# A change to a kernel

A Trainium2 kernel in raw Bass. Each change is traced through the code before it is run; then its result is given, and at the end why.

## The inputs

From the reference program:

~~~python
kernel_name = 'mk_conv_attn_hybrid_d2_conv_nchw512_r4_2d766f'
~~~

The reference program's inputs, by name, type and shape:

~~~text
x: float32 [8, 128, 16, 16]
L0_conv_w_phi: float32 [64, 128]
L0_conv_w_theta: float32 [64, 128]
L0_conv_w_g: float32 [64, 128]
L0_conv_w_mask: float32 [128, 64]
L1_attn_qkv_w: float32 [384, 128]
L1_attn_proj_w: float32 [128, 128]
L1_attn_proj_b: float32 [128]
L1_ffn_kernel: float32 [128, 128]
L1_ffn_bias: float32 [128]
L1_ffn_input_scale: float32 [1]
L1_ffn_kernel_scale: float32 [1]
L1_ffn_output_grad_scale: float32 [1]
~~~

## The kernel

This version passes the check below. Parts that the changes do not touch are left out, as marked.

~~~python
from contextlib import ExitStack
import concourse.bass as bass
from concourse import mybir
F32 = mybir.dt.float32
BF16 = mybir.dt.bfloat16
FP8 = mybir.dt.float8e4
ALU = mybir.AluOpType
ACT = mybir.ActivationFunctionType
AX = mybir.AxisListType
UNITS = 8
C = 128
HALF = 128
TOK = 2 * HALF
INTER = 64
HEADS = 8
PAIRS = HEADS // 2
D = C // HEADS
RADIUS = (4, 8)
KINDS = len(RADIUS)
QW = C // HEADS
KW = QW + 2 * RADIUS[1]
WINDOWS = TOK // QW
BANKS = 2
WB = WINDOWS // BANKS
PAD = RADIUS[1]
PADDED = PAD + TOK + PAD
SCALE = float(D) ** -0.5
NEG = -1.0e37
LN_EPS = 1e-5
E4M3_MAX = 448.0
TINY = 2.0 ** -5
ACT_HEADS = 3
def hybrid_block_kernel(nc, x, w_phi, w_theta, w_g, w_mask, qkv_w, proj_w, proj_b,
                        ffn_kernel, ffn_bias, input_scale, kernel_scale, out):
    ctx = ExitStack()
    with ctx:
        def sb(name, shape, dt=F32):
            return ctx.enter_context(nc.sbuf_tensor(name, shape, dt))
        def sem(name):
            return ctx.enter_context(nc.semaphore(name))
# ... lines 41 to 67 left out
        scale_prod = sb("scale_prod", [C, 1])
        identity = sb("identity", [C, C])
        head_mask = sb("head_mask", [C, HEADS])
        pair_mask = sb("pair_mask", [C, PAIRS])
        parity_mask = sb("parity_mask", [C, 2])
        query_sel = sb("query_sel", [QW, HEADS, QW], BF16)
        band_mask = sb("band_mask", [QW, WINDOWS, KINDS, KW], BF16)
        minus_half = sb("minus_half", [HALF, 2])
        ln_eps = sb("ln_eps", [HALF, 2])
        t_all = sb("t_all", [HALF, UNITS, TOK])
        tb_all = sb("tb_all", [HALF, UNITS, TOK])
        out_all = sb("out_all", [C, UNITS, TOK])
        x_cur = sb("x_cur", [C, TOK])
# ... lines 81 to 84 left out
        e_sb = sb("e_sb", [HALF, HALF])
        g_sb = sb("g_sb", [HALF, TOK])
# ... lines 87 to 89 left out
        rstd1 = sb("rstd1", [HALF, 2])
        z_sb = sb("z_sb", [HALF, TOK])
        zt_sb = sb("zt_sb", [C, TOK])
        qt_sb = sb("qt_sb", [C, TOK])
        q_bd = sb("q_bd", [C, WINDOWS, HEADS, QW])
        k_pad = sb("k_pad", [C, PADDED])
        v_pad = sb("v_pad", [C, PADDED])
        v_win = sb("v_win", [C, WINDOWS, 32])
        v_bd = sb("v_bd", [C, WINDOWS, C])
        row_max = sb("row_max", [C, BANKS, WB, KINDS])
        row_sum = sb("row_sum", [C, BANKS, WB, KINDS])
        row_inv = sb("row_inv", [C, BANKS, WB, KINDS])
        diff = sb("diff", [C, BANKS, WB, KINDS, KW])
        expd = sb("expd", [C, BANKS, WB, KINDS, KW])
        prob2 = sb("prob2", [C, BANKS, WB, KINDS, KW])
        prob = sb("prob", [C, BANKS, WB, KW])
        prob_t = sb("prob_t", [C, BANKS, WB, 32])
        att_even = sb("att_even", [C, WINDOWS, QW])
        att_t = sb("att_t", [C, WINDOWS, QW])
        t2_sb = sb("t2_sb", [HALF, TOK])
# ... lines 110 to 120 left out
        bank = [ctx.enter_context(nc.psum_tensor(f"bank{i}", [128, 512], F32)) for i in range(8)]
        ps_u, ps_attn, ps_zt = bank[0][:, 0:TOK], bank[0][:, 0:HALF], bank[0][:, 0:TOK]
        ps_g, ps_t = bank[1][:, 0:TOK], bank[1][:, 0:TOK]
        ps_q, ps_k = bank[2][:, 0:TOK], bank[2][:, TOK:2 * TOK]
        ps_v = bank[3][:, 0:TOK]
        ps_scores = [bank[4 + g][:, :] for g in range(BANKS)]
        ps_pv, ps_z2t, ps_t2t = bank[6][:, :], bank[6][:, 0:TOK], bank[6][:, TOK:2 * TOK]
        ps_proj, ps_ffn = bank[7][:, 0:TOK], bank[7][:, 0:TOK]
        bilinear_in, gmask_in, qkv_in, proj_in = sem("bilinear_in"), sem("gmask_in"), sem("qkv_in"), sem("proj_in")
        ffn_in = sem("ffn_in")
        pool_const = sem("pool_const")
        identity_made, masks_made, heads_made, zeros_made = (
            sem("identity_made"), sem("masks_made"), sem("heads_made"), sem("zeros_made"))
        weight_mm, weight_done = sem("weight_mm"), sem("weight_done")
        quant_step, parity_made, kernel_done = sem("quant_step"), sem("parity_made"), sem("kernel_done")
        x_in = sem("x_in")
        u_mm, u_done = sem("u_mm"), sem("u_done")
        attn_mm, g_mm = sem("attn_mm"), sem("g_mm")
        nmax_done, e_done, inv_done, g_done = sem("nmax_done"), sem("e_done"), sem("inv_done"), sem("g_done")
        t_mm, t_kept = sem("t_mm"), sem("t_kept")
        stats1, aggr1, var1, rstd1_done = sem("stats1"), sem("aggr1"), sem("var1"), sem("rstd1_done")
        z_done, zt_mm, zt_done = sem("z_done"), sem("zt_mm"), sem("zt_done")
        qkv_mm, k_done, v_done, q_done = sem("qkv_mm"), sem("k_done"), sem("v_done"), sem("q_done")
        qbd_act, qbd_dve, vwin_done, vbd_done = sem("qbd_act"), sem("qbd_dve"), sem("vwin_done"), sem("vbd_done")
        tb_done = sem("tb_done")
        scores_mm = [sem(f"scores_mm{g}") for g in range(BANKS)]
        max_done = [sem(f"max_done{g}") for g in range(BANKS)]
        diff_done = [sem(f"diff_done{g}") for g in range(BANKS)]
        exp_done = [sem(f"exp_done{g}") for g in range(BANKS)]
        sum_done = [sem(f"sum_done{g}") for g in range(BANKS)]
        rinv_done = [sem(f"rinv_done{g}") for g in range(BANKS)]
        scaled = [sem(f"scaled{g}") for g in range(BANKS)]
        prob_done = [sem(f"prob_done{g}") for g in range(BANKS)]
        probt_done = [sem(f"probt_done{g}") for g in range(BANKS)]
        pv_mm, even_done, att_done = sem("pv_mm"), sem("even_done"), sem("att_done")
# ... lines 156 to 160 left out
        def wait(engine, s, units):
            if not (isinstance(units, int) and units <= 0):
                engine.wait_ge(s, units)
        def part(engine):
            engine.wait_ge(zeros_made, 1)
        def pipeline(engine, step):
            for k in range(3):
                step(k, True, k >= 1, k >= 2)
            with engine.Fori(3, UNITS) as k:
                step(k, True, True, True)
            step(UNITS, False, True, True)
            step(UNITS + 1, False, False, True)
        block = ctx.enter_context(nc.Block())
        @block.sync
        def _(sp):
            sp.dma_start(x_cur[:, :], x[0]).then_inc(x_in, 16)
            sp.dma_start(g_w[:, :], w_g).then_inc(gmask_in, 16)
            sp.dma_start(mask_w[:, :], w_mask).then_inc(gmask_in, 16)
            sp.dma_start(qkv_rows[:, :, :], qkv_w.rearrange("(t o) c -> o t c", t=3)).then_inc(qkv_in, 16)
            def load(u):
                sp.wait_ge(t_mm, u)
                sp.dma_start(x_cur[:, :], x[u]).then_inc(x_in, 16)
            def store(u):
                sp.wait_ge(out_done, u + 1)
                sp.dma_start(out[u], out_all[:, u, :]).then_inc(out_sent, 16)
            load(1)
            load(2)
            with sp.Fori(3, UNITS) as u:
                load(u)
                store(u - 3)
            for u in range(UNITS - 3, UNITS):
                store(u)
            sp.wait_ge(out_sent, 16 * UNITS)
        @block.tensor
        def _(pe):
            mm = nc.tensor.matmul
            pe.wait_ge(bilinear_in, 32)
            mm(bank[0][:, 0:C], theta_w[:, :], phi_w[:, :], start=True, stop=True).then_inc(weight_mm, 1)
            pe.wait_ge(identity_made, 1)
            pe.wait_ge(gmask_in, 32)
            nc.tensor.transpose(bank[1][0:INTER, 0:C], mask_w[:, :], identity[:, :]).then_inc(weight_mm, 1)
            pe.wait_ge(qkv_in, 16)
            for i in range(3):
                nc.tensor.transpose(bank[3][:, i * C:(i + 1) * C], qkv_rows[:, i, :], identity[:, :]).then_inc(weight_mm, 1)
            pe.wait_ge(proj_in, 32)
            nc.tensor.transpose(bank[3][:, 3 * C:4 * C], proj_rows[:, :], identity[:, :]).then_inc(weight_mm, 1)
            pe.wait_ge(weight_done, 2)
            mm(bank[2][:, 0:C], g_w[:, :], mask_wt[:, :], start=True, stop=True).then_inc(weight_mm, 1)
            pe.wait_ge(weight_done, 5)
            pe.wait_ge(masks_made, 1)
            pe.wait_ge(zeros_made, 1)
            def halves(s):
                return slice(s * HALF, (s + 1) * HALF)
            def apply_bilinear(u):
                pe.wait_ge(x_in, 16 * (u + 1))
                mm(ps_u, bilinear_t[:, :], x_cur[:, :], start=True, stop=True).then_inc(u_mm, 1)
            def attention_and_g(u):
                wait(pe, u_done, u + 1)
                for s in range(2):
                    last = mm(ps_attn, x_cur[:, halves(s)], u_sb[:, halves(s)], start=(s == 0), stop=(s == 1))
                last.then_inc(attn_mm, 1)
                for s in range(2):
                    last = mm(ps_g[:, halves(s)], x_cur[:, halves(s)], gmask_t[:, :], start=True, stop=True)
                last.then_inc(g_mm, 1)
            def mix_tokens(u):
                wait(pe, e_done, u + 1)
                wait(pe, g_done, u + 1)
                mm(ps_t, e_sb[:, :], g_sb[:, :], start=True, stop=False)
                for s in range(2):
                    last = mm(ps_t[:, halves(s)], x_cur[:, halves(s)], identity[:, :], start=False, stop=(s == 1))
                last.then_inc(t_mm, 1)
            def turn_z(u):
                wait(pe, z_done, u + 1)
                for s in range(2):
                    last = nc.tensor.transpose(ps_zt[:, halves(s)], z_sb[:, halves(s)], identity[:, :])
                last.then_inc(zt_mm, 1)
            def project_qkv(u):
                wait(pe, zt_done, u + 1)
                wait(pe, v_done, u)
                for i, o in ((1, ps_k), (2, ps_v), (0, ps_q)):
                    last = mm(o, qkv_t[:, i, :], zt_sb[:, :], start=True, stop=True)
                last.then_inc(qkv_mm, 1)
            def scores(u, g):
                if g == 0:
                    wait(pe, qbd_act, u + 1)
                    wait(pe, qbd_dve, u + 1)
                    wait(pe, k_done, u + 1)
                wait(pe, diff_done[g], u)
                mm(ps_scores[g], query_sel[:, :, :].rearrange("p h q -> p (h q)"),
                   band_mask[:, g * WB:(g + 1) * WB, :, :].rearrange("p w k n -> p (w k n)"),
                   start=True, stop=False)
                for w in range(g * WB, (g + 1) * WB):
                    o = ps_scores[g].rearrange("p (w n) -> p w n", w=WB)[:, w - g * WB, :]
                    keys = k_pad[:, w * QW:w * QW + KW].unsqueeze(1).to_broadcast([C, KINDS, KW])
                    last = mm(o, q_bd[:, w, :, :].rearrange("p h q -> p (h q)"), keys,
                              start=False, stop=(w == (g + 1) * WB - 1))
                last.then_inc(scores_mm[g], 1)
            def weigh_values(u):
                wait(pe, vbd_done, u + 1)
                for g in range(BANKS):
                    wait(pe, probt_done[g], u + 1)
                    for w in range(WB):
                        at = g * WB + w
                        last = mm(ps_pv[:, at * 32:(at + 1) * 32], v_bd[:, at, :], prob_t[:, g, w, :],
                                  start=True, stop=True)
                last.then_inc(pv_mm, 1)
            def project(u):
                wait(pe, att_done, u + 1)
                a = att_t[:, :, :].rearrange("p w q -> p (w q)")
                for s in range(2):
                    last = mm(ps_proj[:, halves(s)], a[:, halves(s)], proj_t[:, :], start=True, stop=True)
                last.then_inc(proj_mm, 1)
            def turn_back(u):
                wait(pe, z2_done, u + 1)
                for s in range(2):
                    nc.tensor.transpose(ps_z2t[:, halves(s)], z2_sb[:, halves(s)], identity[:, :])
                for s in range(2):
                    last = nc.tensor.transpose(ps_t2t[:, halves(s)], t2_sb[:, halves(s)], identity[:, :])
                last.then_inc(z2t_mm, 1)
            def feed_forward(u):
                part(pe)
                if isinstance(u, int) and u == 0:
                    pe.wait_ge(kernel_done, 3)
                wait(pe, yhalf_done, u + 1)
                wait(pe, tiny8_done, u + 1)
                mm(ps_ffn, kq_twice[:, :], y_half8[:, :], start=True, stop=False)
                mm(ps_ffn, kq[:, :], y_tiny8[:, :], start=False, stop=False)
                mm(ps_ffn, kq_minus[:, :], y_tinyhalf8[:, :], start=False, stop=True).then_inc(ffn_mm, 1)
            def step(k, a, b, c):
                if a:
                    apply_bilinear(k)
                if b:
                    scores(k - 1, 0)
                if a:
                    attention_and_g(k)
                if b:
                    scores(k - 1, 1)
                if c:
                    weigh_values(k - 2)
                if a:
                    mix_tokens(k)
                if c:
                    project(k - 2)
                if a:
                    turn_z(k)
                if c:
                    turn_back(k - 2)
                if a:
                    project_qkv(k)
                if c:
                    feed_forward(k - 2)
            pipeline(pe, step)
        @block.scalar
        def _(act):
            act.dma_start(theta_w[:, :], w_theta).then_inc(bilinear_in, 16)
            act.dma_start(phi_w[:, :], w_phi).then_inc(bilinear_in, 16)
            act.dma_start(proj_rows[:, :], proj_w).then_inc(proj_in, 16)
            act.dma_start(proj_bias[:, :], proj_b.unsqueeze(0).to_broadcast([HALF, C])).then_inc(proj_in, 16)
            act.dma_start(ffn_k[:, :], ffn_kernel).then_inc(ffn_in, 16)
            act.dma_start(bias_raw[:, :], ffn_bias.unsqueeze(1)).then_inc(ffn_in, 16)
            act.dma_start(scales[:, 0:1], input_scale.unsqueeze(0).to_broadcast([C, 1])).then_inc(ffn_in, 16)
            act.dma_start(scales[:, 1:2], kernel_scale.unsqueeze(0).to_broadcast([C, 1])).then_inc(ffn_in, 16)
            nc.scalar.preload_act_table(ACT.Exp)
            act.wait_ge(weight_mm, 1)
            nc.scalar.copy(bilinear_t[:, :], bank[0][:, 0:C]).then_inc(weight_done, 1)
            act.wait_ge(weight_mm, 2)
            nc.scalar.copy(mask_wt[:, :], bank[1][0:INTER, 0:C]).then_inc(weight_done, 1)
            act.wait_ge(weight_mm, 6)
            nc.scalar.copy(qkv_t[:, :, :].rearrange("p t c -> p (t c)"), bank[3][:, 0:3 * C]).then_inc(weight_done, 1)
            nc.scalar.copy(proj_t[:, :], bank[3][:, 3 * C:4 * C]).then_inc(weight_done, 1)
            act.wait_ge(weight_mm, 7)
            nc.scalar.copy(gmask_t[:, :], bank[2][:, 0:C]).then_inc(weight_done, 1)
            act.wait_ge(heads_made, 1)
            act.wait_ge(parity_made, 1)
            def copy_u(u):
                wait(act, u_mm, u + 1)
                wait(act, attn_mm, u)
                nc.scalar.copy(u_sb[:, :], ps_u).then_inc(u_done, 1)
            def column_exp(u):
                wait(act, nmax_done, u + 1)
                wait(act, t_mm, u)
                nc.scalar.activation(e_sb[:, :], ps_attn, ACT.Exp, bias=col_nmax[:, 0:1], scale=1.0,
                                     accum_out=col_sum[:, 0:1]).then_inc(e_done, 1)
            def scale_g(u):
                wait(act, g_mm, u + 1)
                wait(act, inv_done, u + 1)
                nc.scalar.activation(g_sb[:, :], ps_g, ACT.Copy, scale=col_inv[:, 0:1]).then_inc(g_done, 1)
            def keep_t(u):
                wait(act, t_mm, u + 1)
                nc.scalar.copy(t_all[:, u, :], ps_t).then_inc(t_kept, 1)
            def copy_zt(u):
                wait(act, zt_mm, u + 1)
                nc.scalar.copy(zt_sb[:, :], ps_zt).then_inc(zt_done, 1)
            def copy_qkv(u):
                wait(act, qkv_mm, u + 1)
                wait(act, scores_mm[1], u)
                nc.scalar.copy(k_pad[:, PAD:PAD + TOK], ps_k).then_inc(k_done, 1)
                wait(act, qbd_dve, u)
                nc.scalar.copy(qt_sb[:, :], ps_q).then_inc(q_done, 1)
                for h in range(ACT_HEADS):
                    last = nc.scalar.activation(q_bd[:, :, h, :], ps_q.rearrange("p (w q) -> p w q", q=QW),
                                                ACT.Copy, scale=head_mask[:, h:h + 1])
                last.then_inc(qbd_act, 1)
                wait(act, vwin_done, u)
                nc.scalar.mul(v_pad[:, PAD:PAD + TOK], ps_v, 1.0 / KINDS).then_inc(v_done, 1)
            def band_exp(u, g):
                wait(act, diff_done[g], u + 1)
                wait(act, scaled[g], u)
                wait(act, sum_done[g], u)
                nc.scalar.activation(expd[:, g].rearrange("p w k n -> p (w k n)"),
                                     diff[:, g].rearrange("p w k n -> p (w k n)"),
                                     ACT.Exp, scale=SCALE).then_inc(exp_done[g], 1)
            def pick_even(u):
                wait(act, pv_mm, u + 1)
                wait(act, att_done, u)
                nc.scalar.activation(att_even[:, :, :],
                                     ps_pv.rearrange("p (w e q) -> p w e q", e=2, q=QW)[:, :, 0, :],
                                     ACT.Copy, scale=parity_mask[:, 0:1]).then_inc(even_done, 1)
            def spread_values(u):
                wait(act, vwin_done, u + 1)
                wait(act, pv_mm, u)
                for i in range(PAIRS):
                    last = nc.scalar.activation(v_bd[:, :, 32 * i:32 * (i + 1)], v_win[:, :, :], ACT.Copy,
                                                scale=pair_mask[:, i:i + 1])
                last.then_inc(vbd_done, 1)
            def add_bias(u):
                if isinstance(u, int) and u == 0:
                    act.wait_ge(quant_step, 2)
                wait(act, z2t_mm, u + 1)
                wait(act, y_done, u + 1)
                wait(act, out_done, u)
                nc.scalar.activation(t2b[:, :], ps_t2t, ACT.Identity, bias=bias_col[:, 0:1],
                                     scale=1.0).then_inc(t2b_done, 1)
            def tiny_to_fp8(u):
                part(act)
                wait(act, ytiny_done, u + 1)
                wait(act, ffn_mm, u)
                nc.scalar.activation(y_tiny8[:, :], y_tiny[:, :], ACT.Copy, saturate=False)
                nc.scalar.activation(y_tinyhalf8[:, :], y_tiny[:, :], ACT.Copy, scale=0.5,
                                     saturate=False).then_inc(tiny8_done, 1)
            def step(k, a, b, c):
                if a:
                    copy_u(k)
                if b:
                    band_exp(k - 1, 0)
                if a:
                    column_exp(k)
                    scale_g(k)
                if b:
                    band_exp(k - 1, 1)
                if c:
                    pick_even(k - 2)
                if a:
                    keep_t(k)
                if b:
                    spread_values(k - 1)
                if a:
                    copy_zt(k)
                if c:
                    add_bias(k - 2)
                    tiny_to_fp8(k - 2)
                if a:
                    copy_qkv(k)
            pipeline(act, step)
        @block.vector
        def _(dve):
            v = nc.vector
            dve.wait_ge(heads_made, 1)
            v.tensor_reduce(parity_mask[:, :], head_mask[:, :].rearrange("p (i e) -> p e i", e=2),
                            AX.X, ALU.add).then_inc(parity_made, 1)
            def quantise_kernel():
                dve.wait_ge(ffn_in, 64)
# ... lines 433 to 435 left out
                v.reciprocal(scale_inv[:, :], scales[:, :]).then_inc(quant_step, 1)
                v.tensor_tensor(scale_prod[:, :], scales[:, 0:1], scales[:, 1:2], ALU.mult).then_inc(quant_step, 1)
                dve.wait_ge(quant_step, 4)
                v.tensor_scalar(ffn_ks[:, :], ffn_k[:, :], scale_inv[:, 1:2], E4M3_MAX, ALU.mult, ALU.min).then_inc(quant_step, 1)
                dve.wait_ge(quant_step, 5)
                v.tensor_scalar(k_half8[:, :], ffn_ks[:, :], -E4M3_MAX, 0.5, ALU.max, ALU.mult, saturate=False).then_inc(quant_step, 1)
                v.tensor_scalar(ffn_kc[:, :], ffn_ks[:, :], TINY, -TINY, ALU.min, ALU.max).then_inc(quant_step, 1)
                dve.wait_ge(quant_step, 7)
                v.tensor_scalar(k_tiny8[:, :], ffn_kc[:, :], 1.0, None, ALU.mult, saturate=False).then_inc(quant_step, 1)
# ... lines 445 to 455 left out
            def halves(s):
                return slice(s * HALF, (s + 1) * HALF)
            def column_max(u):
                wait(dve, attn_mm, u + 1)
                v.tensor_reduce(col_nmax[:, :], ps_attn, AX.X, ALU.max, negate=True).then_inc(nmax_done, 1)
            def column_inverse(u):
                wait(dve, e_done, u + 1)
                wait(dve, g_done, u)
                v.reciprocal(col_inv[:, :], col_sum[:, :]).then_inc(inv_done, 1)
            def stats_first(u):
                wait(dve, t_kept, u + 1)
                v.bn_stats(st1[:, 0, :], t_all[:, u, halves(0)])
                v.bn_stats(st1[:, 1, :], t_all[:, u, halves(1)]).then_inc(stats1, 1)
                part(dve)
                wait(dve, stats1, u + 1)
                v.bn_aggr(mv1[:, 0, :], st1[:, 0, :])
                v.bn_aggr(mv1[:, 1, :], st1[:, 1, :]).then_inc(aggr1, 1)
            def norm_first(u):
                wait(dve, rstd1_done, u + 1)
                wait(dve, zt_mm, u)
                for s in range(2):
                    last = v.tensor_scalar(z_sb[:, halves(s)], t_all[:, u, halves(s)], mv1[:, s, 0:1],
                                           rstd1[:, s:s + 1], ALU.subtract, ALU.mult)
                last.then_inc(z_done, 1)
            def spread_heads(u):
                wait(dve, q_done, u + 1)
                wait(dve, scores_mm[1], u)
                for h in range(ACT_HEADS, HEADS):
                    last = v.tensor_scalar(q_bd[:, :, h, :], qt_sb[:, :].rearrange("p (w q) -> p w q", q=QW),
                                           head_mask[:, h:h + 1], None, ALU.mult)
                last.then_inc(qbd_dve, 1)
            def window_values(u):
                wait(dve, v_done, u + 1)
                wait(dve, vbd_done, u)
                windows = bass.AP(v_pad, 0, [[PADDED, C], [QW, WINDOWS], [1, KW]])
                v.transpose(v_win[:, :, :], windows).then_inc(vwin_done, 1)
            def subtract_max(u, g):
                wait(dve, scores_mm[g], u + 1)
                s = ps_scores[g].rearrange("p (w k n) -> p w k n", w=WB, k=KINDS)
                v.tensor_reduce(row_max[:, g], s, AX.X, ALU.max).then_inc(max_done[g], 1)
                wait(dve, max_done[g], u + 1)
                wait(dve, exp_done[g], u)
                v.tensor_tensor(diff[:, g], s, row_max[:, g].unsqueeze(3).to_broadcast([C, WB, KINDS, KW]),
                                ALU.subtract).then_inc(diff_done[g], 1)
            def row_sums(u, g):
                wait(dve, exp_done[g], u + 1)
                v.tensor_reduce(row_sum[:, g], expd[:, g], AX.X, ALU.add).then_inc(sum_done[g], 1)
                wait(dve, sum_done[g], u + 1)
                wait(dve, scaled[g], u)
                v.reciprocal(row_inv[:, g], row_sum[:, g]).then_inc(rinv_done[g], 1)
            def turn_probs(u, g):
                wait(dve, prob_done[g], u + 1)
                wait(dve, pv_mm, u)
                v.transpose(prob_t[:, g].rearrange("p w n -> p (w n)"),
                            prob[:, g].rearrange("p w n -> p (w n)")).then_inc(probt_done[g], 1)
            def pick_odd(u):
                wait(dve, even_done, u + 1)
                wait(dve, proj_mm, u)
                v.scalar_tensor_tensor(att_t[:, :, :], ps_pv.rearrange("p (w e q) -> p w e q", e=2, q=QW)[:, :, 1, :],
                                       parity_mask[:, 1:2], att_even[:, :, :], ALU.mult, ALU.add).then_inc(att_done, 1)
            def residual(u):
                wait(dve, proj_mm, u + 1)
                wait(dve, tb_done, u + 1)
                wait(dve, z2t_mm, u)
                v.tensor_tensor(t2_sb[:, :], ps_proj, tb_all[:, u, :], ALU.add).then_inc(t2_done, 1)
            def stats_second(u):
                wait(dve, t2_done, u + 1)
                v.bn_stats(st2[:, 0, :], t2_sb[:, halves(0)])
                v.bn_stats(st2[:, 1, :], t2_sb[:, halves(1)]).then_inc(stats2, 1)
                part(dve)
                wait(dve, stats2, u + 1)
                v.bn_aggr(mv2[:, 0, :], st2[:, 0, :])
                v.bn_aggr(mv2[:, 1, :], st2[:, 1, :]).then_inc(aggr2, 1)
            def norm_second(u):
                wait(dve, rstd2_done, u + 1)
                for s in range(2):
                    last = v.tensor_scalar(z2_sb[:, halves(s)], t2_sb[:, halves(s)], mv2[:, s, 0:1],
                                           rstd2[:, s:s + 1], ALU.subtract, ALU.mult)
                last.then_inc(z2_done, 1)
            def quantise(u):
                wait(dve, z2t_mm, u + 1)
                wait(dve, tiny8_done, u)
                wait(dve, ffn_mm, u)
                v.tensor_scalar(y_sb[:, :], ps_z2t, scale_inv[:, 0:1], E4M3_MAX, ALU.mult, ALU.min).then_inc(y_done, 1)
                wait(dve, y_done, u + 1)
                v.tensor_scalar(y_tiny[:, :], y_sb[:, :], TINY, -TINY, ALU.min, ALU.max).then_inc(ytiny_done, 1)
                v.tensor_scalar(y_half8[:, :], y_sb[:, :], -E4M3_MAX, 0.5, ALU.max, ALU.mult,
                                saturate=False).then_inc(yhalf_done, 1)
            def result(u):
                wait(dve, ffn_mm, u + 1)
                wait(dve, t2b_done, u + 1)
                v.scalar_tensor_tensor(out_all[:, u, :], ps_ffn, scale_prod[:, 0:1], t2b[:, :],
                                       ALU.mult, ALU.add).then_inc(out_done, 1)
            def step(k, a, b, c):
                if b:
                    subtract_max(k - 1, 0)
                if a:
                    column_max(k)
                    column_inverse(k)
                if b:
                    subtract_max(k - 1, 1)
                    row_sums(k - 1, 0)
                if c:
                    pick_odd(k - 2)
                if a:
                    stats_first(k)
                if b:
                    row_sums(k - 1, 1)
                if c:
                    residual(k - 2)
                    stats_second(k - 2)
                if a:
                    norm_first(k)
                if b:
                    turn_probs(k - 1, 0)
                if c:
                    norm_second(k - 2)
                    quantise(k - 2)
                if a:
                    spread_heads(k)
                    window_values(k)
                if b:
                    turn_probs(k - 1, 1)
                if c:
                    result(k - 2)
                if isinstance(k, int) and k == 0:
                    quantise_kernel()
            pipeline(dve, step)
        @block.gpsimd
        def _(pool):
            p = nc.gpsimd
            p.memset(identity[:, :], 0.0).then_inc(pool_const, 1)
            pool.wait_ge(pool_const, 1)
            p.affine_select(out=identity[:, :], in_=identity[:, :], compare_op=ALU.not_equal, fill=1.0, base=0,
                            pattern=[[-1, C]], channel_multiplier=1).then_inc(identity_made, 1)
            p.memset(head_mask[:, :], 1.0)
            p.memset(pair_mask[:, :], 1.0).then_inc(pool_const, 1)
            steps = 2
            for sign in (1, -1):
                for m, wide, n in ((head_mask, D, HEADS), (pair_mask, 2 * D, PAIRS)):
                    pool.wait_ge(pool_const, steps)
                    p.affine_select(out=m[:, :], in_=m[:, :], compare_op=ALU.is_ge, fill=0.0,
                                    base=0 if sign == 1 else wide - 1, pattern=[[-sign * wide, n]],
                                    channel_multiplier=sign).then_inc(pool_const, 1)
                    steps += 1
            pool.wait_ge(pool_const, steps)
            p.memset(query_sel[:, :, :], 0.0).then_inc(heads_made, 1)
            pool.wait_ge(heads_made, 1)
            p.affine_select(out=query_sel[:, :, :], in_=query_sel[:, :, :], compare_op=ALU.not_equal, fill=1.0, base=0,
                            pattern=[[0, HEADS], [-1, QW]], channel_multiplier=1).then_inc(pool_const, 1)
            p.memset(band_mask[:, :, :, :], 0.0).then_inc(pool_const, 1)
            steps += 2
            pool.wait_ge(pool_const, steps)
            for kind, r in enumerate(RADIUS):
                for sign in (1, -1):
                    m = band_mask[:, :, kind, :]
                    p.affine_select(out=m, in_=m, compare_op=ALU.is_ge, fill=NEG, base=r - sign * PAD,
                                    pattern=[[0, WINDOWS], [sign, KW]], channel_multiplier=-sign).then_inc(pool_const, 1)
                    steps += 1
                    pool.wait_ge(pool_const, steps)
            m = band_mask[:, 0, :, 0:PAD]
            p.memset(m, NEG)
            m = band_mask[:, WINDOWS - 1, :, KW - PAD:KW]
            p.memset(m, NEG).then_inc(masks_made, 1)
            p.memset(k_pad[:, 0:PAD], 0.0)
            p.memset(k_pad[:, PAD + TOK:PADDED], 0.0)
            p.memset(v_pad[:, 0:PAD], 0.0)
            p.memset(v_pad[:, PAD + TOK:PADDED], 0.0).then_inc(zeros_made, 1)
            p.memset(minus_half[:, :], -0.5)
            p.memset(ln_eps[:, :], LN_EPS).then_inc(pool_const, 1)
            pool.wait_ge(pool_const, steps + 1)
            def rstd_first(u):
                wait(pool, aggr1, u + 1)
                p.tensor_tensor(ve1[:, :], mv1[:, :, 1], ln_eps[:, :], ALU.add).then_inc(var1, 1)
                wait(pool, var1, u + 1)
                p.tensor_tensor(rstd1[:, :], ve1[:, :], minus_half[:, :], ALU.pow).then_inc(rstd1_done, 1)
            def rstd_second(u):
                wait(pool, aggr2, u + 1)
                p.tensor_tensor(ve2[:, :], mv2[:, :, 1], ln_eps[:, :], ALU.add).then_inc(var2, 1)
                wait(pool, var2, u + 1)
                p.tensor_tensor(rstd2[:, :], ve2[:, :], minus_half[:, :], ALU.pow).then_inc(rstd2_done, 1)
            def add_proj_bias(u):
                wait(pool, t_kept, u + 1)
                b = proj_bias[:, :].unsqueeze(1).to_broadcast([HALF, 2, C])
                p.tensor_tensor(tb_all[:, u, :].rearrange("p (s c) -> p s c", s=2),
                                t_all[:, u, :].rearrange("p (s c) -> p s c", s=2), b, ALU.add).then_inc(tb_done, 1)
            def scale_probs(u, g):
                wait(pool, rinv_done[g], u + 1)
                p.tensor_tensor(prob2[:, g], expd[:, g],
                                row_inv[:, g].unsqueeze(3).to_broadcast([C, WB, KINDS, KW]), ALU.mult).then_inc(scaled[g], 1)
                wait(pool, scaled[g], u + 1)
                wait(pool, probt_done[g], u)
                p.tensor_tensor(prob[:, g], prob2[:, g, :, 0, :], prob2[:, g, :, 1, :], ALU.add).then_inc(prob_done[g], 1)
            def step(k, a, b, c):
                if b:
                    add_proj_bias(k - 1)
                    scale_probs(k - 1, 0)
                if a:
                    rstd_first(k)
                if b:
                    scale_probs(k - 1, 1)
                if c:
                    rstd_second(k - 2)
            pool.wait_ge(proj_in, 32)
            pipeline(pool, step)
_INS = ['x', 'L0_conv_w_phi', 'L0_conv_w_theta', 'L0_conv_w_g', 'L0_conv_w_mask', 'L1_attn_qkv_w',
        'L1_attn_proj_w', 'L1_attn_proj_b', 'L1_ffn_kernel', 'L1_ffn_bias', 'L1_ffn_input_scale',
        'L1_ffn_kernel_scale']
def kernel(**inputs):
# ... lines 665 to 670 left out
    for name in _INS:
# ... lines 672 to 676 left out
        args.append(nc.dram_tensor(f"in_{name}_dram", a.shape, _mybir.dt.from_np(a.dtype), kind="ExternalInput").ap())
    args.append(nc.dram_tensor("out_0_dram", (UNITS, C, TOK), _mybir.dt.float32, kind="ExternalOutput").ap())
# ... lines 679 to 682 left out
~~~

## The check

Each version is built for the chip and then run in the instruction-level simulator with its race detector on. The run must end, and the outputs must be finite and agree with the reference within bounds. A version can fail by a data race, a semaphore race, a deadlock, NaN or inf, wrong values, a read of memory that it has not written, or a refusal by the build. The simulator fills memory that was never written with NaN and refuses most reads of bytes that still belong to an earlier tile.

## Change 1, to the kernel above

~~~diff
--- before.py
+++ after.py
@@ -29,7 +29,7 @@
 LN_EPS = 1e-5
 E4M3_MAX = 448.0
 TINY = 2.0 ** -5
-ACT_HEADS = 3
+QUAD = 2 * D
 def hybrid_block_kernel(nc, x, w_phi, w_theta, w_g, w_mask, qkv_w, proj_w, proj_b,
                         ffn_kernel, ffn_bias, input_scale, kernel_scale, out):
     ctx = ExitStack()
@@ -68,10 +68,11 @@
         scale_prod = sb("scale_prod", [C, 1])
         identity = sb("identity", [C, C])
         head_mask = sb("head_mask", [C, HEADS])
-        pair_mask = sb("pair_mask", [C, PAIRS])
         parity_mask = sb("parity_mask", [C, 2])
         query_sel = sb("query_sel", [QW, HEADS, QW], BF16)
-        band_mask = sb("band_mask", [QW, WINDOWS, KINDS, KW], BF16)
+        wide_mask = sb("wide_mask", [QW, WINDOWS, KW], BF16)
+        narrow_rows = sb("narrow_rows", [QW, KW], BF16)
+        narrow_mask = sb("narrow_mask", [C, KW])
         minus_half = sb("minus_half", [HALF, 2])
         ln_eps = sb("ln_eps", [HALF, 2])
         t_all = sb("t_all", [HALF, UNITS, TOK])
@@ -90,20 +91,19 @@
         rstd1 = sb("rstd1", [HALF, 2])
         z_sb = sb("z_sb", [HALF, TOK])
         zt_sb = sb("zt_sb", [C, TOK])
-        qt_sb = sb("qt_sb", [C, TOK])
-        q_bd = sb("q_bd", [C, WINDOWS, HEADS, QW])
+        q_pair = sb("q_pair", [C, WINDOWS, 2, QW])
         k_pad = sb("k_pad", [C, PADDED])
         v_pad = sb("v_pad", [C, PADDED])
-        v_win = sb("v_win", [C, WINDOWS, 32])
-        v_bd = sb("v_bd", [C, WINDOWS, C])
-        row_max = sb("row_max", [C, BANKS, WB, KINDS])
-        row_sum = sb("row_sum", [C, BANKS, WB, KINDS])
-        row_inv = sb("row_inv", [C, BANKS, WB, KINDS])
-        diff = sb("diff", [C, BANKS, WB, KINDS, KW])
-        expd = sb("expd", [C, BANKS, WB, KINDS, KW])
-        prob2 = sb("prob2", [C, BANKS, WB, KINDS, KW])
+        v_win = sb("v_win", [C, WINDOWS, QUAD])
+        row_max = sb("row_max", [C, BANKS, KINDS, WB])
+        row_sum = sb("row_sum", [C, BANKS, KINDS, WB])
+        row_inv = sb("row_inv", [C, BANKS, KINDS, WB])
+        narrow = sb("narrow", [C, BANKS, WB, KW])
+        diff = sb("diff", [C, BANKS, KINDS, WB, KW])
+        expd = sb("expd", [C, BANKS, KINDS, WB, KW])
+        prob2 = sb("prob2", [C, BANKS, KINDS, WB, KW])
         prob = sb("prob", [C, BANKS, WB, KW])
-        prob_t = sb("prob_t", [C, BANKS, WB, 32])
+        prob_t = sb("prob_t", [C, BANKS, WB, QUAD])
         att_even = sb("att_even", [C, WINDOWS, QW])
         att_t = sb("att_t", [C, WINDOWS, QW])
         t2_sb = sb("t2_sb", [HALF, TOK])
@@ -123,7 +123,7 @@
         ps_g, ps_t = bank[1][:, 0:TOK], bank[1][:, 0:TOK]
         ps_q, ps_k = bank[2][:, 0:TOK], bank[2][:, TOK:2 * TOK]
         ps_v = bank[3][:, 0:TOK]
-        ps_scores = [bank[4 + g][:, :] for g in range(BANKS)]
+        ps_scores = [bank[4 + g][:, 0:WB * KW].rearrange("p (w n) -> p w n", w=WB) for g in range(BANKS)]
         ps_pv, ps_z2t, ps_t2t = bank[6][:, :], bank[6][:, 0:TOK], bank[6][:, TOK:2 * TOK]
         ps_proj, ps_ffn = bank[7][:, 0:TOK], bank[7][:, 0:TOK]
         bilinear_in, gmask_in, qkv_in, proj_in = sem("bilinear_in"), sem("gmask_in"), sem("qkv_in"), sem("proj_in")
@@ -133,6 +133,7 @@
             sem("identity_made"), sem("masks_made"), sem("heads_made"), sem("zeros_made"))
         weight_mm, weight_done = sem("weight_mm"), sem("weight_done")
         quant_step, parity_made, kernel_done = sem("quant_step"), sem("parity_made"), sem("kernel_done")
+        mask_kept = sem("mask_kept")
         x_in = sem("x_in")
         u_mm, u_done = sem("u_mm"), sem("u_done")
         attn_mm, g_mm = sem("attn_mm"), sem("g_mm")
@@ -140,10 +141,10 @@
         t_mm, t_kept = sem("t_mm"), sem("t_kept")
         stats1, aggr1, var1, rstd1_done = sem("stats1"), sem("aggr1"), sem("var1"), sem("rstd1_done")
         z_done, zt_mm, zt_done = sem("z_done"), sem("zt_mm"), sem("zt_done")
-        qkv_mm, k_done, v_done, q_done = sem("qkv_mm"), sem("k_done"), sem("v_done"), sem("q_done")
-        qbd_act, qbd_dve, vwin_done, vbd_done = sem("qbd_act"), sem("qbd_dve"), sem("vwin_done"), sem("vbd_done")
+        qkv_mm, v_done, qk_done, vwin_done = sem("qkv_mm"), sem("v_done"), sem("qk_done"), sem("vwin_done")
         tb_done = sem("tb_done")
         scores_mm = [sem(f"scores_mm{g}") for g in range(BANKS)]
+        narrow_done = [sem(f"narrow_done{g}") for g in range(BANKS)]
         max_done = [sem(f"max_done{g}") for g in range(BANKS)]
         diff_done = [sem(f"diff_done{g}") for g in range(BANKS)]
         exp_done = [sem(f"exp_done{g}") for g in range(BANKS)]
@@ -209,6 +210,8 @@
             pe.wait_ge(weight_done, 5)
             pe.wait_ge(masks_made, 1)
             pe.wait_ge(zeros_made, 1)
+            mm(bank[6][:, 0:KW], query_sel[:, :, :].rearrange("p h q -> p (h q)"), narrow_rows[:, :],
+               start=True, stop=True).then_inc(weight_mm, 1)
             def halves(s):
                 return slice(s * HALF, (s + 1) * HALF)
             def apply_bilinear(u):
@@ -225,10 +228,10 @@
             def mix_tokens(u):
                 wait(pe, e_done, u + 1)
                 wait(pe, g_done, u + 1)
-                mm(ps_t, e_sb[:, :], g_sb[:, :], start=True, stop=False)
-                for s in range(2):
-                    last = mm(ps_t[:, halves(s)], x_cur[:, halves(s)], identity[:, :], start=False, stop=(s == 1))
-                last.then_inc(t_mm, 1)
+                for s in range(2):
+                    mm(ps_t[:, halves(s)], x_cur[:, halves(s)], identity[:, :], start=(s == 0), stop=False,
+                       is_transpose=True)
+                mm(ps_t, e_sb[:, :], g_sb[:, :], start=False, stop=True).then_inc(t_mm, 1)
             def turn_z(u):
                 wait(pe, z_done, u + 1)
                 for s in range(2):
@@ -236,33 +239,36 @@
                 last.then_inc(zt_mm, 1)
             def project_qkv(u):
                 wait(pe, zt_done, u + 1)
-                wait(pe, v_done, u)
+                wait(pe, qk_done, u)
                 for i, o in ((1, ps_k), (2, ps_v), (0, ps_q)):
                     last = mm(o, qkv_t[:, i, :], zt_sb[:, :], start=True, stop=True)
                 last.then_inc(qkv_mm, 1)
             def scores(u, g):
                 if g == 0:
-                    wait(pe, qbd_act, u + 1)
-                    wait(pe, qbd_dve, u + 1)
-                    wait(pe, k_done, u + 1)
+                    wait(pe, qk_done, u + 1)
                 wait(pe, diff_done[g], u)
-                mm(ps_scores[g], query_sel[:, :, :].rearrange("p h q -> p (h q)"),
-                   band_mask[:, g * WB:(g + 1) * WB, :, :].rearrange("p w k n -> p (w k n)"),
-                   start=True, stop=False)
-                for w in range(g * WB, (g + 1) * WB):
-                    o = ps_scores[g].rearrange("p (w n) -> p w n", w=WB)[:, w - g * WB, :]
-                    keys = k_pad[:, w * QW:w * QW + KW].unsqueeze(1).to_broadcast([C, KINDS, KW])
-                    last = mm(o, q_bd[:, w, :, :].rearrange("p h q -> p (h q)"), keys,
-                              start=False, stop=(w == (g + 1) * WB - 1))
+                mm(bank[4 + g][:, 0:WB * KW], query_sel[:, :, :].rearrange("p h q -> p (h q)"),
+                   wide_mask[:, g * WB:(g + 1) * WB, :].rearrange("p w n -> p (w n)"), start=True, stop=False)
+                for w in range(WB):
+                    at = (g * WB + w) * QW
+                    for i in range(PAIRS):
+                        q = slice(QUAD * i, QUAD * (i + 1))
+                        last = mm(ps_scores[g][q, w, :],
+                                  q_pair[q, g * WB + w, :, :].rearrange("p e q -> p (e q)"),
+                                  k_pad[q, at:at + KW], start=False, stop=(w == WB - 1))
                 last.then_inc(scores_mm[g], 1)
             def weigh_values(u):
-                wait(pe, vbd_done, u + 1)
                 for g in range(BANKS):
+                    part(pe)
+                    if g == 0:
+                        wait(pe, vwin_done, u + 1)
                     wait(pe, probt_done[g], u + 1)
                     for w in range(WB):
-                        at = g * WB + w
-                        last = mm(ps_pv[:, at * 32:(at + 1) * 32], v_bd[:, at, :], prob_t[:, g, w, :],
-                                  start=True, stop=True)
+                        at = (g * WB + w) * QUAD
+                        for i in range(PAIRS):
+                            q = slice(QUAD * i, QUAD * (i + 1))
+                            last = mm(ps_pv[q, at:at + QUAD], v_win[q, g * WB + w, :], prob_t[q, g, w, :],
+                                      start=True, stop=True)
                 last.then_inc(pv_mm, 1)
             def project(u):
                 wait(pe, att_done, u + 1)
@@ -330,8 +336,8 @@
             nc.scalar.copy(proj_t[:, :], bank[3][:, 3 * C:4 * C]).then_inc(weight_done, 1)
             act.wait_ge(weight_mm, 7)
             nc.scalar.copy(gmask_t[:, :], bank[2][:, 0:C]).then_inc(weight_done, 1)
-            act.wait_ge(heads_made, 1)
             act.wait_ge(parity_made, 1)
+            act.wait_ge(zeros_made, 1)
             def copy_u(u):
                 wait(act, u_mm, u + 1)
                 wait(act, attn_mm, u)
@@ -353,22 +359,20 @@
                 nc.scalar.copy(zt_sb[:, :], ps_zt).then_inc(zt_done, 1)
             def copy_qkv(u):
                 wait(act, qkv_mm, u + 1)
-                wait(act, scores_mm[1], u)
-                nc.scalar.copy(k_pad[:, PAD:PAD + TOK], ps_k).then_inc(k_done, 1)
-                wait(act, qbd_dve, u)
-                nc.scalar.copy(qt_sb[:, :], ps_q).then_inc(q_done, 1)
-                for h in range(ACT_HEADS):
-                    last = nc.scalar.activation(q_bd[:, :, h, :], ps_q.rearrange("p (w q) -> p w q", q=QW),
-                                                ACT.Copy, scale=head_mask[:, h:h + 1])
-                last.then_inc(qbd_act, 1)
                 wait(act, vwin_done, u)
                 nc.scalar.mul(v_pad[:, PAD:PAD + TOK], ps_v, 1.0 / KINDS).then_inc(v_done, 1)
+                wait(act, scores_mm[1], u)
+                nc.scalar.copy(k_pad[:, PAD:PAD + TOK], ps_k)
+                for e in range(2):
+                    last = nc.scalar.activation(q_pair[:, :, e, :], ps_q.rearrange("p (w q) -> p w q", q=QW),
+                                                ACT.Copy, scale=parity_mask[:, e:e + 1])
+                last.then_inc(qk_done, 1)
             def band_exp(u, g):
                 wait(act, diff_done[g], u + 1)
                 wait(act, scaled[g], u)
                 wait(act, sum_done[g], u)
-                nc.scalar.activation(expd[:, g].rearrange("p w k n -> p (w k n)"),
-                                     diff[:, g].rearrange("p w k n -> p (w k n)"),
+                nc.scalar.activation(expd[:, g].rearrange("p k w n -> p (k w n)"),
+                                     diff[:, g].rearrange("p k w n -> p (k w n)"),
                                      ACT.Exp, scale=SCALE).then_inc(exp_done[g], 1)
             def pick_even(u):
                 wait(act, pv_mm, u + 1)
@@ -376,13 +380,6 @@
                 nc.scalar.activation(att_even[:, :, :],
                                      ps_pv.rearrange("p (w e q) -> p w e q", e=2, q=QW)[:, :, 0, :],
                                      ACT.Copy, scale=parity_mask[:, 0:1]).then_inc(even_done, 1)
-            def spread_values(u):
-                wait(act, vwin_done, u + 1)
-                wait(act, pv_mm, u)
-                for i in range(PAIRS):
-                    last = nc.scalar.activation(v_bd[:, :, 32 * i:32 * (i + 1)], v_win[:, :, :], ACT.Copy,
-                                                scale=pair_mask[:, i:i + 1])
-                last.then_inc(vbd_done, 1)
             def add_bias(u):
                 if isinstance(u, int) and u == 0:
                     act.wait_ge(quant_step, 2)
@@ -412,9 +409,6 @@
                     pick_even(k - 2)
                 if a:
                     keep_t(k)
-                if b:
-                    spread_values(k - 1)
-                if a:
                     copy_zt(k)
                 if c:
                     add_bias(k - 2)
@@ -425,6 +419,8 @@
         @block.vector
         def _(dve):
             v = nc.vector
+            dve.wait_ge(weight_mm, 8)
+            v.tensor_copy(narrow_mask[:, :], bank[6][:, 0:KW]).then_inc(mask_kept, 1)
             dve.wait_ge(heads_made, 1)
             v.tensor_reduce(parity_mask[:, :], head_mask[:, :].rearrange("p (i e) -> p e i", e=2),
                             AX.X, ALU.add).then_inc(parity_made, 1)
@@ -477,25 +473,24 @@
                     last = v.tensor_scalar(z_sb[:, halves(s)], t_all[:, u, halves(s)], mv1[:, s, 0:1],
                                            rstd1[:, s:s + 1], ALU.subtract, ALU.mult)
                 last.then_inc(z_done, 1)
-            def spread_heads(u):
-                wait(dve, q_done, u + 1)
-                wait(dve, scores_mm[1], u)
-                for h in range(ACT_HEADS, HEADS):
-                    last = v.tensor_scalar(q_bd[:, :, h, :], qt_sb[:, :].rearrange("p (w q) -> p w q", q=QW),
-                                           head_mask[:, h:h + 1], None, ALU.mult)
-                last.then_inc(qbd_dve, 1)
             def window_values(u):
                 wait(dve, v_done, u + 1)
-                wait(dve, vbd_done, u)
+                wait(dve, pv_mm, u)
                 windows = bass.AP(v_pad, 0, [[PADDED, C], [QW, WINDOWS], [1, KW]])
                 v.transpose(v_win[:, :, :], windows).then_inc(vwin_done, 1)
             def subtract_max(u, g):
                 wait(dve, scores_mm[g], u + 1)
-                s = ps_scores[g].rearrange("p (w k n) -> p w k n", w=WB, k=KINDS)
-                v.tensor_reduce(row_max[:, g], s, AX.X, ALU.max).then_inc(max_done[g], 1)
+                v.tensor_reduce(row_max[:, g, 1, :], ps_scores[g], AX.X, ALU.max)
+                v.tensor_tensor(narrow[:, g], ps_scores[g], narrow_mask[:, :].unsqueeze(1).to_broadcast([C, WB, KW]),
+                                ALU.add).then_inc(narrow_done[g], 1)
+                wait(dve, narrow_done[g], u + 1)
+                v.tensor_reduce(row_max[:, g, 0, :], narrow[:, g], AX.X, ALU.max).then_inc(max_done[g], 1)
+                wait(dve, exp_done[g], u)
+                v.tensor_tensor(diff[:, g, 1], ps_scores[g],
+                                row_max[:, g, 1].unsqueeze(2).to_broadcast([C, WB, KW]), ALU.subtract)
                 wait(dve, max_done[g], u + 1)
-                wait(dve, exp_done[g], u)
-                v.tensor_tensor(diff[:, g], s, row_max[:, g].unsqueeze(3).to_broadcast([C, WB, KINDS, KW]),
+                v.tensor_tensor(diff[:, g, 0], narrow[:, g],
+                                row_max[:, g, 0].unsqueeze(2).to_broadcast([C, WB, KW]),
                                 ALU.subtract).then_inc(diff_done[g], 1)
             def row_sums(u, g):
                 wait(dve, exp_done[g], u + 1)
@@ -572,7 +567,6 @@
                     norm_second(k - 2)
                     quantise(k - 2)
                 if a:
-                    spread_heads(k)
                     window_values(k)
                 if b:
                     turn_probs(k - 1, 1)
@@ -588,34 +582,33 @@
             pool.wait_ge(pool_const, 1)
             p.affine_select(out=identity[:, :], in_=identity[:, :], compare_op=ALU.not_equal, fill=1.0, base=0,
                             pattern=[[-1, C]], channel_multiplier=1).then_inc(identity_made, 1)
-            p.memset(head_mask[:, :], 1.0)
-            p.memset(pair_mask[:, :], 1.0).then_inc(pool_const, 1)
+            p.memset(head_mask[:, :], 1.0).then_inc(pool_const, 1)
             steps = 2
             for sign in (1, -1):
-                for m, wide, n in ((head_mask, D, HEADS), (pair_mask, 2 * D, PAIRS)):
-                    pool.wait_ge(pool_const, steps)
-                    p.affine_select(out=m[:, :], in_=m[:, :], compare_op=ALU.is_ge, fill=0.0,
-                                    base=0 if sign == 1 else wide - 1, pattern=[[-sign * wide, n]],
-                                    channel_multiplier=sign).then_inc(pool_const, 1)
-                    steps += 1
+                pool.wait_ge(pool_const, steps)
+                p.affine_select(out=head_mask[:, :], in_=head_mask[:, :], compare_op=ALU.is_ge, fill=0.0,
+                                base=0 if sign == 1 else D - 1, pattern=[[-sign * D, HEADS]],
+                                channel_multiplier=sign).then_inc(pool_const, 1)
+                steps += 1
             pool.wait_ge(pool_const, steps)
             p.memset(query_sel[:, :, :], 0.0).then_inc(heads_made, 1)
             pool.wait_ge(heads_made, 1)
             p.affine_select(out=query_sel[:, :, :], in_=query_sel[:, :, :], compare_op=ALU.not_equal, fill=1.0, base=0,
                             pattern=[[0, HEADS], [-1, QW]], channel_multiplier=1).then_inc(pool_const, 1)
-            p.memset(band_mask[:, :, :, :], 0.0).then_inc(pool_const, 1)
-            steps += 2
+            p.memset(wide_mask[:, :, :], 0.0).then_inc(pool_const, 1)
+            p.memset(narrow_rows[:, :], 0.0).then_inc(pool_const, 1)
+            steps += 3
             pool.wait_ge(pool_const, steps)
-            for kind, r in enumerate(RADIUS):
-                for sign in (1, -1):
-                    m = band_mask[:, :, kind, :]
+            for sign in (1, -1):
+                for m, r, pattern in ((narrow_rows[:, :], RADIUS[0], [[sign, KW]]),
+                                      (wide_mask[:, :, :], RADIUS[1], [[0, WINDOWS], [sign, KW]])):
                     p.affine_select(out=m, in_=m, compare_op=ALU.is_ge, fill=NEG, base=r - sign * PAD,
-                                    pattern=[[0, WINDOWS], [sign, KW]], channel_multiplier=-sign).then_inc(pool_const, 1)
+                                    pattern=pattern, channel_multiplier=-sign).then_inc(pool_const, 1)
                     steps += 1
                     pool.wait_ge(pool_const, steps)
-            m = band_mask[:, 0, :, 0:PAD]
+            m = wide_mask[:, 0, 0:PAD]
             p.memset(m, NEG)
-            m = band_mask[:, WINDOWS - 1, :, KW - PAD:KW]
+            m = wide_mask[:, WINDOWS - 1, KW - PAD:KW]
             p.memset(m, NEG).then_inc(masks_made, 1)
             p.memset(k_pad[:, 0:PAD], 0.0)
             p.memset(k_pad[:, PAD + TOK:PADDED], 0.0)
@@ -642,10 +635,10 @@
             def scale_probs(u, g):
                 wait(pool, rinv_done[g], u + 1)
                 p.tensor_tensor(prob2[:, g], expd[:, g],
-                                row_inv[:, g].unsqueeze(3).to_broadcast([C, WB, KINDS, KW]), ALU.mult).then_inc(scaled[g], 1)
+                                row_inv[:, g].unsqueeze(3).to_broadcast([C, KINDS, WB, KW]), ALU.mult).then_inc(scaled[g], 1)
                 wait(pool, scaled[g], u + 1)
                 wait(pool, probt_done[g], u)
-                p.tensor_tensor(prob[:, g], prob2[:, g, :, 0, :], prob2[:, g, :, 1, :], ALU.add).then_inc(prob_done[g], 1)
+                p.tensor_tensor(prob[:, g], prob2[:, g, 0], prob2[:, g, 1], ALU.add).then_inc(prob_done[g], 1)
             def step(k, a, b, c):
                 if b:
                     add_proj_bias(k - 1)
~~~

### Trace

1. The hunks, in order.
- `ACT_HEADS` goes and `QUAD = 2 * D` = 32 arrives.
- `pair_mask`, `qt_sb`, `q_bd`, `v_bd` and `band_mask` go. `wide_mask`, `narrow_rows`, `narrow_mask`, `q_pair` and `narrow` arrive. The row and probability buffers put KINDS before WB.
- `ps_scores` becomes a view of columns 0:256 of banks 4 and 5.
- Semaphores: `mask_kept`, `qk_done` and `narrow_done` are added. `k_done`, `q_done`, `qbd_*` and `vbd_done` are removed.
- PE: a setup matmul into bank 6 (`weight_mm` 8), a transposing residual in `mix_tokens`, 32x32 matmuls in `scores` and `weigh_values`, and a wait on `qk_done` in `project_qkv`.
- ACT: `copy_qkv` is reordered, `spread_values` removed, and `zeros_made` replaces `heads_made`.
- DVE: `narrow_mask` copy, `spread_heads` removed, `window_values` waits on `pv_mm`, `subtract_max` rewritten.
- Pool: masks rebuilt, and `scale_probs` reindexed.

2. Setup order. DVE begins with `dve.wait_ge(weight_mm, 8)`. Could this block the start? PE reaches the eighth increment after `weight_done` 5, `masks_made` and `zeros_made`. ACT makes its five `weight_done` increments before `act.wait_ge(parity_made, 1)`, and Pool's mask work waits on nothing from DVE. The chain ends without a cycle.

3. Pool counts. `pool_const` is 1 after identity and 2 after `head_mask`. Two selects bring it to 4, matching `steps`. The three instructions `query_sel`, `wide_mask` and `narrow_rows` bring it to 7, matching `steps += 3`. Four selects bring it to 11. The final `steps + 1` is 12, supplied by the `ln_eps` memset. The counts agree.

4. `narrow_mask`. The operands are `query_sel` as [16,128] and `narrow_rows` as [16,32], giving [128,32]; `KW` is 16+16=32. DVE copies it and increments `mask_kept`, which nobody waits on. Is its later read in `subtract_max` ordered? DVE's next increment is `parity_made`. ACT waits on that before `copy_qkv(0)`, whose `qk_done` lets PE issue `scores(0,0)`, whose `scores_mm[0]` DVE awaits. The read therefore lies behind a cross-engine chain that starts at a later instruction of DVE's FIFO. The bank 6 reuse lies behind `vwin_done` in the same way.

5. `scores` layout. Pair i uses partitions 32i..32i+31 as rows and writes partitions 32i..32i+31. `q_pair` masked by parity gives column e*16+q, so output partition 32i+16e+q is head 2i+e, matching `query_sel`. The mask matmul starts the whole bank; the small ones add with `start=False`, so one `first_mm` covers all four quadrants. The starts 0/32/64/96 are permitted.
   Row tiles: quadrant 3 is written by the mask matmul on row group 0, then by row group 3. The Trainium skill (PSUM) reports a collision for different row tiles of one tiling mode in one bank × quadrant; here the modes differ (128 columns, then 32). This stays a possible hazard, neither closed nor certain.

6. `mix_tokens`. The s=0 transpose starts bank 1, and s=1 lands in columns 128:256 where the bits are clear. The product then adds with `start=False`. The operands are fp32, and the skill's PSUM page says an fp32 transpose did set the bits, so adding is the expected effect.

7. `subtract_max`. `row_max[:, g, 1]` has no increment, but `narrow_done` comes from the next DVE instruction and is awaited before `row_max[:, g, 1]` is read. `narrow` is awaited by `narrow_done`, and row 0's maximum by `max_done`. Rewriting `narrow` at u+1 is behind `scores_mm[g]`, which PE issues only after `diff_done[g]`. Each tensor_tensor has at most one PSUM input. Masks that add up reach about -2e37, which is finite.

8. `copy_qkv`. `v_pad` waits on `vwin_done` u, and `k_pad` and `q_pair` on `scores_mm[1]` u. `project_qkv(u)` waits on `qk_done` u, whose increment follows the reads of `ps_v`, `ps_k` and `ps_q` in ACT's FIFO. Losing `v_done` there is harmless.

9. Removed blocks. `spread_values` waited on `vwin_done` u+1 and `pv_mm` u, and incremented `vbd_done`. `window_values` formerly waited on `vbd_done` u, which ACT supplied without needing `weigh_values(u-1)`, because `v_bd` separated `v_win` from PE. Now PE reads `v_win` directly and DVE has `wait(dve, pv_mm, u)`. Can that wait be met at the place where DVE meets it?

10. Trip 0, `step(0, True, False, False)`. DVE runs `window_values(0)`; `wait` with integer 0 emits nothing. `vwin_done` becomes 1 and `pv_mm` is 0. No `turn_probs` runs, since b is false.

11. Trip 1, `step(1, True, True, False)`. DVE order is `subtract_max(0,0)`, column work, `subtract_max(0,1)`, `row_sums(0,0)`, `stats_first(1)`, `row_sums(0,1)`, `norm_first(1)`, `turn_probs(0,0)`, then `window_values(1)`, then `turn_probs(0,1)`. `window_values(1)` first waits on `v_done` 2, which ACT's `copy_qkv(1)` gives after `vwin_done` 1. Next it waits on `pv_mm` 1.

12. Who gives `pv_mm` 1? Only `last.then_inc(pv_mm, 1)` in `weigh_values(0)`, issued by PE in step 2. At g=1 it executes `wait(pe, probt_done[g], u + 1)`, that is `probt_done[1]` ≥ 1. The only increment of `probt_done[1]` is in `turn_probs(0, 1)`, which stands behind `window_values(1)` in DVE's in-order stream. DVE waits for PE, and PE for DVE's next block. `turn_probs(0,1)` itself would need only `prob_done[1]` 1, which Pool can supply, and no `pv_mm` at u=0; it simply is never reached.

13. Can another path release it? `probt_done[0]` is 1 from `turn_probs(0,0)`, so PE issues its g=0 matmuls, but these carry no increment. No other instruction increments `pv_mm`, and the shared `v_win` has one buffer. The wait value is an immediate 1 in the unrolled head of `pipeline`, not a loop quirk. The cycle is closed on every schedule.

14. Remaining places. `scale_probs` uses `prob2[:, g, 0]` and `prob2[:, g, 1]`, shape [128,8,32] each, consistent with `row_inv` unsqueezed at 3. `band_exp` flattens in matching order. Left-out lines of `kernel` and `quantise_kernel` do not enter the cycle.

15. Weighing. The row-tile question of step 5 is only possible and would be met earlier, in `scores(0,0)`. The cycle of steps 11 to 13 is certain: DVE is expected to stop at `pv_mm` ≥ 1 in `window_values(1)`, with PE stopped at `probt_done[1]` ≥ 1 in `weigh_values(0)`. The forecast is a deadlock.

Verdict before the run: it deadlocks (chance of passing: 3 in 100).

### Result

The version deadlocked.

~~~text
DeadlockException: Deadlock detected!
simulate(): machine quiescent with 49 timeline(s) still parked — deadlock:
  core 0 I-1093: parked on SemWait { wait: SyncWait { sync_type: semaphore, id: 159, ant_name: Some("pv_mm"), wait_mode: sem_ge_imm, wait_value: Some(1), wait_reg: None }, receive_overhead_ns: 7 }
  core 0 I-1441: parked on SemWait { wait: SyncWait { sync_type: semaphore, id: 151, ant_name: Some("rinv_done0"), wait_mode: sem_ge_imm, wait_value: Some(2), wait_reg: None }, receive_overhead_ns: 35 }
  core 0 I-1533: parked on SemWait { wait: SyncWait { sync_type: semaphore, id: 125, ant_name: Some("t_mm"), wait_mode: sem_ge_reg, wait_value: None, wait_reg: Some("SP_SP___fori_60_i_snap_63") }, receive_overhead_ns: 0 }
[cut]
~~~

## Trying a fix

Steps 11 to 13 found this. The parked `pv_mm` wait for 1 is `window_values(1)`; `rinv_done0` at 2 is Pool in `scale_probs(1, 0)`, so `prob_done[1]` was already supplied. `turn_probs(k - 1, 1)` must precede `window_values(k)`; the new `v_win` guard stays.

~~~diff
--- before.py
+++ after.py
@@ -567,8 +567,8 @@
                     norm_second(k - 2)
                     quantise(k - 2)
+                if b:
+                    turn_probs(k - 1, 1)
                 if a:
                     window_values(k)
-                if b:
-                    turn_probs(k - 1, 1)
                 if c:
                     result(k - 2)
~~~

`turn_probs(k - 1, 1)` needs only `prob_done[1]` at k and `pv_mm` at k - 1. PE can then finish `weigh_values(k - 1)` in its next step, before anything there needs `result(k - 2)` or `vwin_done` k + 1, and `window_values(k)` is released. No count changes. The remaining risk is a fault the deadlock hid, chiefly the tiled matmuls of `weigh_values` or the values after the transposing residual. Chance of passing: 87 in 100.

The patched version passed the check.

The run confirms that `turn_probs(k - 1, 1)` ahead of `window_values(k)` lets the whole pipeline finish with values in bounds; the patched version was not run on a chip. It cures the fault and keeps the `pv_mm` guard on `v_win`.

## Why change 1 failed

The deciding rule comes from the code: a wait must not stand ahead, in one engine's in-order stream, of what its increment needs. Before the change `window_values(u)` waited for `vbd_done` u, which ACT's `spread_values(u - 1)` gave after `pv_mm` u - 1, so no cycle closed. The Trainium skill's hang guide lists unsatisfiable semaphore waits as a cause, so a chip would be expected to hang too (not run).

The trace in hindsight. Steps 9 to 13 decided it and hold: the moved wait, DVE's order in trip 1 and the single source of `probt_done[1]`. The row-tile doubt of step 5 is not settled: the patch leaves `scores` untouched, so the patched version has the same matmuls, and its pass in the simulator says nothing of the chip. The transpose followed by accumulation in step 6 passed there with values in bounds and likewise stays unproved on a chip. No step in the cycle rests on a left-out line.

To carry over. When a removed intermediate buffer moves a reuse wait onto the final consumer's semaphore, list what that consumer needs, directly or through other engines, and check that none of it stands behind the new wait in the waiting engine's own stream, in every trip where the wait is emitted.
